# A change to a kernel

A Trainium2 kernel in raw Bass. Each change is traced through the code before it is run; then its result is given, and at the end why.

## The inputs

From the reference program:

~~~python
kernel_name = 'mk_decoder_preln_d1_seqx_r4_e0db53'
~~~

The reference program's inputs, by name, type and shape:

~~~text
x: float32 [64, 128, 512]
ctx_2048: float32 [64, 128, 512]
L0_attn_in_proj_w: float32 [2048, 512]
L0_attn_conv_w: float32 [1024, 1, 4]
L0_attn_conv_b: float32 [1024]
L0_attn_x_proj_w: float32 [160, 1024]
L0_attn_dt_proj_w: float32 [1024, 128]
L0_attn_dt_proj_b: float32 [1024]
L0_attn_A_log: float32 [1024, 16]
L0_attn_D: float32 [1024]
L0_attn_out_proj_w: float32 [512, 1024]
L0_xattn_w_in: float32 [384, 128]
L0_xattn_b_in: float32 [384]
L0_xattn_w_out: float32 [128, 128]
L0_xattn_b_out: float32 [128]
L0_xattn_w_ct: float32 [128, 128]
L0_xattn_b_ct: float32 [128]
L0_ffn_router_w: float32 [8, 512]
L0_ffn_down_w: float32 [8, 16, 512]
L0_ffn_up_w: float32 [8, 512, 16]
~~~

## The kernel

This version passes the check below. Parts that the changes do not touch are left out, as marked.

~~~python
import concourse.bass as bass
from concourse import mybir
from contextlib import ExitStack
def decoder_layer(nc, x_d, ctx_d, w_in_d, conv_w_d, conv_b_d, w_xt_d, w_xbc_d, w_dt_d, dt_b_d, a_log_d,
                  d_skip_d, w_outp_d, w_qk_d, b_qk_d, w_v_d, b_v_d, w_o_d, w_ct_d, b_ct_d,
                  w_router_d, w_down_d, w_up_d, ident_d, ident_bf_d, ident4_d, band_d, iota_d, out_d):
    F32, BF, U32 = mybir.dt.float32, mybir.dt.bfloat16, mybir.dt.uint32
    ALU, ACT, AX = mybir.AluOpType, mybir.ActivationFunctionType, mybir.AxisListType
    P = 128
    B, T, H = x_d.shape
    GB = 2
    NG = B // GB
    NT = GB * T
    KH = H // P
    I = w_outp_d.shape[1] * P
    NI = I // P
    NQ = NI // 2
    N = a_log_d.shape[2]
    KC = conv_w_d.shape[2]
    NHEAD, DH = 8, 16
    NJ = 2
    NE = w_router_d.shape[2]
    EPS = 1e-5
    NBLK = H // P
    WIN = 2 * P
# ... lines 26 to 35 left out
    PS_Y, PS_B, PS_ATT = 2, 3, 4
    NSPREAD = 6
    stack = ExitStack()
    with stack:
        def sb(name, shape, dt=F32):
            return stack.enter_context(nc.sbuf_tensor(name, shape, dt))
        def sem(name):
            return stack.enter_context(nc.semaphore(name))
# ... lines 44 to 47 left out
        w_xbc = sb("w_xbc", [P, NI, 2 * N])
# ... lines 49 to 63 left out
        ident = sb("ident", [P, P])
# ... lines 65 to 67 left out
        iota = sb("iota", [P, NE])
        neg_half = sb("neg_half", [P, GB])
        held = sb("held", [P, 2])
        x_res = sb("x_res", [P, GB, H])
        x_new = sb("x_new", [P, GB, H])
        x_att = sb("x_att", [P, GB, H])
        xt_a = sb("xt_a", [P, KH, NT])
        hc0 = sb("hc0", [P, NI, NT])
# ... lines 76 to 88 stand in the diff
        yz = sb("yz", [P, NI, NT])
        probs_mem = sb("probs_mem", [P, 4 * 4 * WIN])
        qk = sb("qk", [P, 4, H])
        o_sb = sb("o_sb", [P, NJ, H])
        rden = sb("rden", [P, NBLK * NHEAD])
        xb = sb("xb", [P, H])
        enc = sb("enc", [P, H])
        v_aug = sb("v_aug", [P, NBLK, NHEAD, 32])
        nmax = sb("nmax", [P, NBLK, NJ, P])
        eps = sb("eps", [P, 1])
        zeros = sb("zeros", [P, 2 * GB])
        ln_sum = {k: sb("ln_sum_" + k, [P, GB]) for k in "ate"}
# ... lines 101 to 107 stand in the diff
                size *= d
            v = mem[:, at:at + size]
            if len(dims) == 1:
                return v
            names = "abcd"[:len(dims)]
# ... lines 113 to 124 stand in the diff
        x_in, xres_in, x_out, enc_in = sem("x_in"), sem("xres_in"), sem("x_out"), sem("enc_in")
        win_in = [sem(f"win_in_{k}") for k in range(2)]
        const_done, setup_done, a_exp = sem("const_done"), sem("setup_done"), sem("a_exp")
        da_reset, st_open, bo_ps, bo_done, att_zero = sem("da_reset"), sem("st_open"), sem("bo_ps"), sem("bo_done"), sem("att_zero")
        ln_stat, ln_aggr, ln_eps, ln_rstd, ln_shift, ln_out = [
            {k: sem(f"{what}_{k}") for k in "ate"} for what in ("ln_stat", "ln_aggr", "ln_eps", "ln_rstd", "ln_shift", "ln_out")]
        xt_ps = {k: sem("xt_ps_" + k) for k in "ae"}
        xt_done = {k: sem("xt_done_" + k) for k in "ae"}
        hin_ps, gin_ps, tap3_done, tap_done, conv_done, u_done, gate_done, gate_act = [
            sem(k) for k in ("hin_ps", "gin_ps", "tap3_done", "tap_done", "conv_done", "u_done", "gate_done", "gate_act")]
        ts_ps, ts_done, bc_ps, bc_made, bc_out, da_zeroed = [
            sem(k) for k in ("ts_ps", "ts_done", "bc_ps", "bc_made", "bc_out", "da_zeroed")]
        bc_in = [sem(f"bc_in_{r}") for r in range(RS)]
        dt_ps, z_done, sp_abs, sp_exp, sp_ln, sp_one, sp_c, sp_d, dt_done, du_done = [
            sem(k) for k in ("dt_ps", "z_done", "sp_abs", "sp_exp", "sp_ln", "sp_one", "sp_c", "sp_d", "dt_done", "du_done")]
        da_done, dbx_done, h_done, hcd_done, hcp_done, hc_used = [
            sem(k) for k in ("da_done", "dbx_done", "h_done", "hcd_done", "hcp_done", "hc_used")]
        skip_done, y_done, ytr_ps, yz_done, outp_ps, x1_done = [
            sem(k) for k in ("skip_done", "y_done", "ytr_ps", "yz_done", "outp_ps", "x1_done")]
# ... lines 144 to 157 stand in the diff
                    (w_o, w_o_d), (w_ct, w_ct_d), (b_ct, b_ct_d), (w_router, w_router_d),
                    (w_down, w_down_d), (w_up, w_up_d), (ident, ident_d), (ident_bf, ident_bf_d), (ident4, ident4_d),
                    (band, band_d), (iota, iota_d)]
# ... lines 161 to 168 left out
        def reached(engine, semaphore, count):
            if not (isinstance(count, int) and count <= 0):
                engine.wait_ge(semaphore, count)
        @block.sync
        def _(sp):
# ... lines 174 to 189 left out
            def iteration(g, cur, nxt, p1, p2):
# ... lines 191 to 204 left out
                if p2:
                    sp.wait_ge(x3_done, (g - 1) * GB)
                    sp.dma_start(rows(out_d, g - 2), x_att[:]).then_inc(x_out, 16)
                if nxt:
                    sp.wait_ge(hin_ps, j * NQ + 1)
                    piece(1, 2)
                    sp.wait_ge(hin_ps, j * NQ + 2)
                    piece(0, 3)
                    sp.wait_ge(gin_ps, j * NQ + 1)
                    piece(1, 4)
                    sp.wait_ge(hin_ps, j * NQ + 3)
# ... lines 216 to 218 left out
                if nxt:
                    sp.wait_ge(gin_ps, j * NQ + 2)
                    piece(1, 6)
# ... lines 222 to 229 stand in the diff
                    reached(sp, x2_done, g * GB)
                    sp.dma_start(x_res[:], rows(x_d, g)).then_inc(xres_in, 16)
# ... lines 232 to 234 left out
            with nc.Fori(2, NG - 2, 2, engines=bass.OrderedEngineSet([sp.engine])) as g:
# ... lines 236 to 241 left out
            sp.wait_ge(x_out, NG * 16)
        @block.gpsimd
        def _(pool):
# ... lines 245 to 254 stand in the diff
                                        ALU.pow).then_inc(ln_rstd[use], n)
            def times_b(g, s):
                ic, r = s // RS, s % RS
                q = ic // 2
                if s % (2 * RS) == 0:
                    pool.wait_ge(du_done, g * NQ + q + 1)
# ... lines 261 to 263 left out
                nc.gpsimd.tensor_tensor(
# ... lines 265 to 267 left out
                    bc[:, r, 0:2, :], ALU.mult).then_inc(dbx_done, 1)
# ... lines 269 to 404 left out
        def _(act):
            act.wait_ge(w_loaded, ALL_W)
            nc.scalar.activation(a_neg[:], a_neg[:], ACT.Exp).then_inc(a_exp, 1)
            act.wait_ge(bo_ps, 1)
            nc.scalar.copy(w_o[0:32, 0, :], ps[0:32, 0, 0:P]).then_inc(bo_done, 1)
# ... lines 410 to 416 stand in the diff
                    act.wait_ge(dt_done, g * NQ + ic // 2 + 1)
                if (s - DAR) % SG in DVE_C:
                    reached(act, hcd_done, g * NDC + dvc(s - DAR + 1) if s >= DAR else (g - 1) * NDC + dvc(s - DAR + SG + 1))
                    nc.scalar.copy(ps[:, s % DAR, :].rearrange("p (k t) -> p k t", t=T)[:, :, 0:1],
                                   zeros[:].rearrange("p (k o) -> p k o", o=1)).then_inc(da_reset, 1)
                act.wait_ge(h_done, g * SG + s + 1)
                for n in (2 * r, 2 * r + 1):
                    nc.scalar.activation(
                        ps[:, s % DAR, (n % 2) * NT:(n % 2 + 1) * NT].rearrange("p (b t) -> p b t", b=GB)[:, :, 1:T],
                        delta[:, ic, :].rearrange("p (b t) -> p b t", b=GB)[:, :, 1:T], ACT.Exp,
                        scale=a_neg[:, ic, n:n + 1]).then_inc(da_done, 1)
# ... lines 428 to 431 left out
            def squares(use, g, b):
                i = g * GB + b
                if use == "a":
                    reached(act, yz_done, (g - 1) * NI)
                    reached(act, gate_done, g * NQ)
                    if b:
                        act.wait_ge(ln_aggr["a"], i)
                src = {"a": x_new, "t": x_res, "e": x_att}[use]
                act.wait_ge({"a": ln_stat["a"], "t": x1_done, "e": x2_done}[use], i + 1)
                nc.scalar.activation({"a": ps[:, PS_B, :], "t": ps[:, PS_ATT + b, :], "e": enc[:]}[use], src[:, b, :], ACT.Square,
                                     scale=-float(H), bias=ln_sum[use][:, b:b + 1],
                                     accum_out=ln_var[use][:, b:b + 1]).then_inc(ln_aggr[use], 1)
# ... lines 444 to 447 left out
            def normalise(use, g, b, dst, src, done):
                act.wait_ge(ln_shift[use], g * GB + b + 1)
                nc.scalar.activation(dst, src[:, b, :], ACT.Identity, scale=ln_rs[use][:, b:b + 1],
                                     bias=ln_nm[use][:, b:b + 1]).then_inc(done, 1)
# ... lines 452 to 459 left out
            def step_size(j, q):
                reached(act, du_done, (j - 1) * NQ + q + 1)
                reached(act, da_done, ((j - 1) * SG + 2 * RS * (q + 1)) * 2)
                act.wait_ge(dt_ps, j * NQ + q + 1)
                for a in range(2):
# ... lines 465 to 488 stand in the diff
                nc.scalar.activation(skip[:, ic % 2, :], u[:, ic, :], ACT.Identity,
                                     scale=d_skip[:, ic:ic + 1]).then_inc(skip_done, 1)
            def y_back(g, ic):
                if ic == 0:
                    reached(act, outp_ps, g * GB)
                act.wait_ge(ytr_ps, g * NI + ic + 1)
                nc.scalar.copy(yz[:, ic, :], ps[:, PS_B, 0:NT]).then_inc(yz_done, 1)
            def transposed(use, count, dst, bank):
                act.wait_ge(xt_ps[use], count)
                nc.scalar.copy(dst.rearrange("p a t -> p (a t)"), ps[:, bank, :]).then_inc(xt_done[use], 1)
            def tap3(j, q):
                act.wait_ge(hin_ps, j * NQ + q + 1)
                for a in range(2):
                    ic = 2 * q + a
                    reached(act, u_done, (j - 1) * NQ + q + 1)
                    nc.scalar.activation(hc0[:, ic, :], ps[:, PS_B, a * NT:(a + 1) * NT], ACT.Identity,
                                         scale=conv_w[:, ic, KC - 1:KC], bias=conv_b[:, ic:ic + 1]).then_inc(tap3_done, 1)
# ... lines 506 to 511 left out
            def gate_raw(j, q):
                reached(act, y_done, (j - 1) * NI + 2 * q + 2)
                act.wait_ge(gin_ps, j * NQ + q + 1)
                nc.scalar.copy(gate_t[:, :, 2 * q * P:(2 * q + 2) * P],
                               ps[:, PS_B, :].rearrange("p (b c) -> p b c", b=GB)).then_inc(gate_done, 1)
            def gate_silu(g, h):
                act.wait_ge(gate_done, g * NQ + 2 * h + 2)
                z = gate_t[:, :, 4 * h * P:4 * (h + 1) * P]
                nc.scalar.activation(z, z, ACT.Silu).then_inc(gate_act, 1)
            def ts_copy(j):
                act.wait_ge(ts_ps, j + 1)
# ... lines 523 to 530 stand in the diff
                transposed("a", j * 2 + k + 1, xt_a[:, 2 * k:2 * k + 2, :], PS_B)
            def attention(g, p2, b, what, n=0):
                i = (g - 1) * GB + b
                if what == "qk":
                    act.wait_ge(qk_ps, i * 4 + n + 1)
                    nc.scalar.activation(qk[:, n, :], ps[:, PS_ATT + n % 2, :], ACT.Identity,
                                         scale=0.25 if n < 2 else 1.0, bias=b_qk[:, n:n + 1]).then_inc(qk_done, 1)
                elif what == "v":
                    act.wait_ge(v_ps, i + 1)
                    nc.scalar.copy(v_aug[:, :, :, 0:DH].rearrange("p k h d -> p (k h) d"),
                                   ps[:, PS_ATT, :].rearrange("p (a d) -> p a d", d=DH)).then_inc(v_done, 1)
                elif what == "exp":
                    if b == 0 and n == 0 and p2:
                        act.wait_ge(x3_done, (g - 1) * GB)
                    act.wait_ge(st_ps, i * 4 + n // 2 + 1)
                    blk = n % 4
                    lo, hi, _ = window(blk)
                    nc.scalar.activation(probs[:, :, blk, lo:hi], ps[:, PS_ATT:PS_ATT + 4, (n % 2) * WIN + lo:(n % 2) * WIN + hi],
                                         ACT.Exp).then_inc(p_done, 1)
# ... lines 550 to 561 stand in the diff
                nc.scalar.activation(act_e, ps[:, PS_ATT + 2, 0:NT], ACT.Silu).then_inc(act_done, 1)
            def iteration(g, cur, nxt, p1, p2):
# ... lines 564 to 594 left out
                if p1:
# ... lines 596 to 602 stand in the diff
                    experts_x(g - 2, 1)
                if nxt:
                    squares("a", g + 1, 1)
# ... lines 606 to 617 left out
                if nxt:
# ... lines 619 to 625 stand in the diff
                if nxt:
# ... lines 627 to 642 left out
                if nxt:
# ... lines 644 to 650 stand in the diff
                    x_copy(j, 0)
# ... lines 652 to 665 left out
                    attention(g, p2, 0, "exp", 0)
                    attention(g, p2, 0, "exp", 1)
                if cur:
                    decays(g, 23)
                    decays(g, 24)
                if p1:
                    attention(g, p2, 0, "exp", 2)
                    attention(g, p2, 0, "exp", 3)
                if cur:
# ... lines 675 to 693 left out
                    attention_x(g - 1, 1)
# ... lines 695 to 702 stand in the diff
                    attention(g, p2, 1, "qk", 0)
# ... lines 704 to 709 left out
                if p1:
# ... lines 711 to 718 stand in the diff
                    decays(g, 35)
# ... lines 720 to 735 left out
                if nxt:
                    u_silu(j, 0)
# ... lines 738 to 744 stand in the diff
                    skip_term(g, 6)
                if p1:
                    squares("e", g - 1, 0)
# ... lines 748 to 809 left out
                    attention(g, p2, 1, "o", 1)
# ... lines 811 to 847 stand in the diff
                    skip_term(j, 1)
# ... lines 849 to 860 left out
        def _(pe):
# ... lines 862 to 866 left out
            def transposed_x(g, k, cur, p1):
                j = g + 1
                if k == 0:
                    if p1:
                        pe.wait_ge(yz_done, g * NI)
                    if cur:
                        pe.wait_ge(gate_done, (g + 1) * NQ)
# ... lines 874 to 876 left out
                transposes("a", k, x_new, PS_B)
            def experts_in(g):
                pe.wait_ge(ln_out["e"], (g + 1) * GB)
# ... lines 880 to 889 stand in the diff
                    for b in range(GB):
                        at = (kk % 2) * NT + b * T
                        last = nc.tensor.transpose(ps[:, bank, at:at + T], xn[:, b, kk * P:(kk + 1) * P], ident[:])
# ... lines 893 to 912 left out
            def attention(g, p2, b, what, n=0):
# ... lines 914 to 956 left out
                elif what == "st":
# ... lines 958 to 967 left out
                    for a, blk in enumerate(blks):
                        lo, hi, at = window(blk)
# ... lines 970 to 976 left out
                elif what == "av":
                    pe.wait_ge(p_done, i * 8 + 4 * n + 4)
                    for kb in range(NBLK):
                        lo, hi, at = window(kb)
# ... lines 981 to 986 left out
                elif what == "den":
                    for j in range(NJ):
                        pe.wait_ge(o_done, i * 2 + j + 1)
                        for qb in range(NBLK):
                            last = nc.tensor.transpose(ps[:, PS_ATT + 2 + j, qb * P:(qb + 1) * P], o_sb[:, j, qb * P:(qb + 1) * P],
# ... lines 992 to 1003 stand in the diff
                    for j in range(NJ):
                        last = nc.tensor.matmul(ps[:, PS_ATT + 3, :], w_o[:, j, :], o_sb[:, j, :], start=(j == 0), stop=(j == 1))
                    last.then_inc(wo_ps, 1)
                else:
                    pe.wait_ge(enc_used, i + 1)
                    nc.tensor.matmul(ps[:, PS_ATT + 2, :], w_ct[:], o_sb[:, 0, :], start=True, stop=True).then_inc(ct_ps, 1)
# ... lines 1010 to 1067 left out
            def gate_in(j, q, cur):
# ... lines 1069 to 1073 left out
                elif q == 2:
                    if cur:
                        pe.wait_ge(yz_done, (j - 1) * NI + 7)
                    pe.wait_ge(z_done, j * NI + 6)
                else:
                    pe.wait_ge(z_done, (j + 1) * NI)
# ... lines 1080 to 1085 left out
            def ts_in(j, cur):
                if cur:
                    pe.wait_ge(yz_done, (j - 1) * NI + 5)
                pe.wait_ge(u_done, (j + 1) * NQ)
                for ic in range(NI):
                    last = nc.tensor.matmul(ps[:, PS_B, 0:NT], w_xt[:, ic, :], u[:, ic, :], start=(ic == 0), stop=(ic == NI - 1))
                last.then_inc(ts_ps, 1)
# ... lines 1093 to 1100 stand in the diff
                    if cur:
                        pe.wait_ge(yz_done, (j - 1) * NI + 6)
                    pe.wait_ge(bc_made, j + 1)
                elif q < 3:
                    pe.wait_ge(z_done, j * NI + 2 * q)
                else:
                    pe.wait_ge(gate_done, j * NQ + 3)
# ... lines 1108 to 1321 left out
            iteration(NG, False, False, True, True)
            iteration(NG + 1, False, False, False, True)
# ... lines 1324 to 1330 stand in the diff
            nc.vector.memset(ps[:, 0:DAR, :].rearrange("p s (n t) -> p s n t", t=T)[:, :, :, 0:1], 0.0).then_inc(da_zeroed, 1)
# ... lines 1332 to 1334 left out
            def hold():
                nc.vector.tensor_copy(held[:, 0:1], neg_half[:, 0:1])
            def shift(use, g, b):
                dve.wait_ge(ln_rstd[use], g * GB + b + 1)
# ... lines 1339 to 1356 stand in the diff
                    nc.vector.tensor_tensor(du[:, q % 2, :], z, u[:, 2 * q:2 * q + 2, :].rearrange("p a t -> p (a t)"),
                                            ALU.mult).then_inc(du_done, 1)
            def times_c(g, s):
                dve.wait_ge(h_done, H0 + 1 + g * SG + s)
                nc.vector.tensor_tensor(ring[:, s % RING, :], ps[:, s % DAR, :],
                                        bc[:, s % RS, 2:4, :].rearrange("p a t -> p (a t)"),
                                        ALU.mult).then_inc(hcd_done, 1)
            def y_step(g, ic):
# ... lines 1365 to 1367 left out
                nc.vector.tensor_tensor(yg[:, ic % 2], ps[:, PS_Y, 0:NT].rearrange("p (b c) -> p b c", b=GB),
                                        gate_t[:, :, ic * P:(ic + 1) * P], ALU.mult).then_inc(y_done, 1)
# ... lines 1370 to 1387 left out
            def attention(g, b, what, n=0):
                i = (g - 1) * GB + b
                if what == "max":
                    dve.wait_ge(s_ps, i * 4 + n + 1)
                    nc.vector.tensor_reduce(
                        nmax[:, n].rearrange("p j (a r) -> p a j r", r=32)[:, :, :, DH],
                        ps[:, PS_ATT:PS_ATT + 4, 0:NJ * NEAR].rearrange("p a (j w) -> p a j w", j=NJ),
                        AX.X, ALU.max, negate=True).then_inc(max_done, 1)
                elif what == "addq":
                    for j in range(NJ):
                        dve.wait_ge(shift_ps, i * 2 + j + 1)
                        nc.vector.tensor_tensor(qk[:, j, :], ps[:, PS_ATT + j, :], qk[:, j, :], ALU.add).then_inc(q_done, 1)
                elif what == "rden":
                    dve.wait_ge(den_ps, i + 1)
                    nc.vector.reciprocal(rden[:].rearrange("p (j a) -> p j a", j=NJ), ps[:, PS_ATT + 2:PS_ATT + 4, DH:512:32]).then_inc(rden_done, 1)
                elif what == "on":
                    for j in range(NJ):
                        dve.wait_ge(rrep_ps, i * 2 + j + 1)
                        nc.vector.tensor_tensor(o_sb[:, j, :], ps[:, PS_ATT + 2 + j, :], o_sb[:, j, :], ALU.mult).then_inc(on_done, 1)
                elif what == "enc":
                    dve.wait_ge(enc_in, (i + 1) * 16)
                    dve.wait_ge(wo_ps, i + 1)
                    nc.vector.scalar_tensor_tensor(o_sb[:, 0, :], ps[:, PS_ATT + 3, :], 0.0, enc[:],
                                                   ALU.max, ALU.mult).then_inc(enc_used, 1)
                else:
                    dve.wait_ge(ct_ps, i + 1)
                    if b == 0:
# ... lines 1415 to 1475 stand in the diff
                dve.wait_ge(tap3_done, j * NI + (ic // 2) * 2 + 2)
                for s in range(1, KC):
                    if s > 1:
                        dve.wait_ge(tap_done, (j * NI + ic) * 2 + s - 1)
                    nc.vector.scalar_tensor_tensor(acc[:, :, s:T], src[:, :, 0:T - s],
                                                   conv_w[:, ic, KC - 1 - s:KC - s], acc[:, :, s:T],
                                                   ALU.mult, ALU.add).then_inc(tap_done if s < KC - 1 else conv_done, 1)
            def iteration(g, cur, nxt, p1, p2):
# ... lines 1484 to 1561 left out
                if cur:
                    soft_step(1, g, 2)
# ... lines 1564 to 1569 stand in the diff
                if nxt:
# ... lines 1571 to 1576 left out
                if cur:
                    times_c(g, 25)
                    scan(g, 26)
# ... lines 1580 to 1585 stand in the diff
                if p1:
                    attention(g, 0, "rden")
                if cur:
                    soft_step(4, g, 2)
# ... lines 1590 to 1615 left out
                    attention(g, 1, "max", 0)
# ... lines 1617 to 1623 stand in the diff
                    conv(j, 4)
# ... lines 1625 to 1639 left out
                if cur:
# ... lines 1641 to 1643 left out
                    scan(g, 43)
# ... lines 1645 to 1653 stand in the diff
                    conv(j, 7)
# ... lines 1655 to 1685 left out
                if nxt:
                    soft_step(1, j, 0)
                if cur:
# ... lines 1689 to 1703 stand in the diff
                    soft_step(3, j, 1)
# ... lines 1705 to 1717 left out
def kernel(**inputs):
# ... lines 1719 to 1723 left out
    P, DH, NHEAD, NJ = 128, 16, 8, 2
# ... lines 1725 to 1751 left out
    feeds = {
# ... lines 1753 to 1766 left out
        "ident": np.eye(P, dtype=np.float32), "ident_bf": np.eye(P).astype(bf), "ident4": np.tile(np.eye(32), (4, 4)).astype(bf), "band": band.astype(bf),
        "iota": np.tile(np.arange(8, dtype=np.float32), (P, 1)),
# ... lines 1769 to 1776 left out
~~~

## The check

Each version is built for the chip and then run in the instruction-level simulator with its race detector on. The run must end, and the outputs must be finite and agree with the reference within bounds. A version can fail by a data race, a semaphore race, a deadlock, NaN or inf, wrong values, a read of memory that it has not written, or a refusal by the build. The simulator fills memory that was never written with NaN and refuses most reads of bytes that still belong to an earlier tile.

## Change 1, to the kernel above

~~~diff
--- before.py
+++ after.py
@@ -76,13 +76,12 @@
         u = sb("u", [P, NI, NT])
         gate_t = sb("gate_t", [P, GB, I])
         ts = sb("ts", [P, NT])
-        bc_sb = sb("bc_sb", [2 * N, NT])
+        bc_sb = sb("bc_sb", [P, NT // 4])
         bc = sb("bc", [P, RS, 4, NT])
         delta = sb("delta", [P, NI, NT])
         du = sb("du", [P, 2, 2 * NT])
-        soft = sb("soft", [P, 2 * NT])
-        tmp = sb("tmp", [P, 2 * NT])
-        lnv = sb("lnv", [P, 2 * NT])
+        soft = sb("soft", [P, 4 * NT])
+        tmp = sb("tmp", [P, 4 * NT])
         ring = sb("ring", [P, RING, 2 * NT])
         skip = sb("skip", [P, 2, NT])
         yg = sb("yg", [P, 2, GB, P])
@@ -101,7 +100,7 @@
         ln_var = {k: sb("ln_var_" + k, [P, GB]) for k in "ate"}
         ln_nm = {k: sb("ln_nm_" + k, [P, GB]) for k in "ate"}
         ln_rs = {k: sb("ln_rs_" + k, [P, GB]) for k in "ate"}
-        small = sb("small", [P, 8 * 16 * GB])
+        small = sb("small", [P, 128])
         def part(mem, at, *dims):
             size = 1
             for d in dims:
@@ -113,12 +112,11 @@
             return v.rearrange("p (" + " ".join(names) + ") -> p " + " ".join(names),
                                **dict(zip(names, dims)))
         probs = part(probs_mem, 0, 4, NBLK, WIN)
-        rden_rep = part(probs_mem, 0, NBLK * NHEAD * 32)
         xn_e = part(probs_mem, 0, GB, H)
         xt_e = part(probs_mem, GB * H, KH, NT)
         act_e = part(probs_mem, 2 * GB * H, NT)
         gated = part(probs_mem, 2 * GB * H + NT, NT)
-        g_rep = part(probs_mem, 2 * GB * H + 2 * NT, GB, NE, 16)
+        gate_e = small[:, 68:68 + GB * NE].rearrange("p (b e) -> p b e", b=GB)
         bc_d = nc.dram_tensor("bc_rows", (RS, 4 * NT), F32, kind="Internal").ap()
         ps = stack.enter_context(nc.psum_tensor("ps", [P, 8, 512], F32))
         w_loaded = sem("w_loaded")
@@ -144,14 +142,14 @@
         xb_done, qk_ps, qk_done, v_ps, v_done = [sem(k) for k in ("xb_done", "qk_ps", "qk_done", "v_ps", "v_done")]
         s_ps, max_done, shift_ps, q_done, st_ps, p_done, o_ps, o_done = [
             sem(k) for k in ("s_ps", "max_done", "shift_ps", "q_done", "st_ps", "p_done", "o_ps", "o_done")]
-        den_ps, rden_done, rden_wide, rrep_ps, on_done, wo_ps, enc_used, ct_ps, x2_done = [
-            sem(k) for k in ("den_ps", "rden_done", "rden_wide", "rrep_ps", "on_done", "wo_ps", "enc_used", "ct_ps", "x2_done")]
-        down_ps, act_done, logit_ps, small_done, lexp_done, gate_step, grep_done, gt_ps, gated_done, up_ps, x3_done = [
-            sem(k) for k in ("down_ps", "act_done", "logit_ps", "small_done", "lexp_done", "gate_step", "grep_done",
+        den_ps, rden_done, rrep_ps, on_done, wo_ps, enc_used, ct_ps, x2_done = [
+            sem(k) for k in ("den_ps", "rden_done", "rrep_ps", "on_done", "wo_ps", "enc_used", "ct_ps", "x2_done")]
+        down_ps, act_done, logit_ps, small_done, lexp_done, gate_set, gt_ps, gated_done, up_ps, x3_done = [
+            sem(k) for k in ("down_ps", "act_done", "logit_ps", "small_done", "lexp_done", "gate_set",
                              "gt_ps", "gated_done", "up_ps", "x3_done")]
         H0 = DAR
         U0 = RING
-        NSMALL = 13 - 4 + GB
+        NSMALL = 6 + 2 * GB
         resident = [(conv_w, conv_w_d), (conv_b, conv_b_d), (w_xt, w_xt_d),
                     (w_xbc, w_xbc_d), (w_dt, w_dt_d), (dt_b, dt_b_d), (a_neg, a_log_d), (d_skip, d_skip_d),
                     (w_outp, w_outp_d), (w_qk, w_qk_d), (b_qk, b_qk_d), (w_v, w_v_d), (b_v, b_v_d),
@@ -222,8 +220,10 @@
                     sp.wait_ge(hin_ps, j * NQ + 4)
                     piece(0, 7)
                     sp.wait_ge(bc_made, j + 1)
-                    sp.dma_start(bc_d.rearrange("r (k t) -> (r k) t", k=4), bc_sb[:]).then_inc(bc_out, 16)
-                    sp.wait_ge(bc_out, (j + 1) * 16)
+                    for c in range(4):
+                        sp.dma_start(bc_d.rearrange("r (k t) -> (r k) t", k=4)[:, c * (NT // 4):(c + 1) * (NT // 4)],
+                                     bc_sb[2 * N * c:2 * N * (c + 1), :]).then_inc(bc_out, 16)
+                    sp.wait_ge(bc_out, (j + 1) * 64)
                     for r in range(NSPREAD):
                         spread(j, r)
                 if cur:
@@ -245,10 +245,11 @@
             nc.gpsimd.memset(neg_half[:], -0.5).then_inc(const_done, 1)
             nc.gpsimd.memset(eps[:], EPS).then_inc(const_done, 1)
             nc.gpsimd.memset(zeros[:], 0.0).then_inc(const_done, 1)
+            nc.gpsimd.memset(small[:, 84:128], -1.0).then_inc(const_done, 1)
             nc.gpsimd.memset(v_aug[:, :, :, DH + 1:32], 0.0).then_inc(att_zero, 1)
             nc.gpsimd.memset(v_aug[:, :, :, DH:DH + 1], 1.0).then_inc(att_zero, 1)
             nc.gpsimd.memset(nmax[:], 0.0).then_inc(att_zero, 1)
-            pool.wait_ge(const_done, 3)
+            pool.wait_ge(const_done, 4)
             def rstd(use, g, b, n=1):
                 pool.wait_ge(ln_eps[use], g * GB + b + n)
                 nc.gpsimd.tensor_tensor(ln_rs[use][:, b:b + n], ln_rs[use][:, b:b + n], neg_half[:, 0:n],
@@ -410,7 +411,7 @@
             act.wait_ge(bo_done, 1)
             act.wait_ge(setup_done, 2)
             act.wait_ge(da_zeroed, 1)
-            act.wait_ge(const_done, 3)
+            act.wait_ge(const_done, 4)
             def decays(g, s):
                 ic, r = s // RS, s % RS
                 if s % (2 * RS) == 0:
@@ -465,24 +466,22 @@
                     ic = 2 * q + a
                     nc.scalar.activation(delta[:, ic, :], ps[:, PS_B, a * NT:(a + 1) * NT], ACT.Identity,
                                          bias=dt_b[:, ic:ic + 1]).then_inc(z_done, 1)
-            def soft_exp(g, q):
-                pq = g * NQ + q
-                reached(act, sp_c, pq)
-                reached(act, sp_ln, pq)
-                act.wait_ge(z_done, g * NI + 2 * q + 2)
-                nc.scalar.activation(soft[:], delta[:, 2 * q:2 * q + 2, :].rearrange("p a t -> p (a t)"), ACT.Abs).then_inc(sp_abs, 1)
-                act.wait_ge(sp_abs, pq + 1)
+            def soft_exp(g, h):
+                pp = g * 2 + h
+                reached(act, dt_done, pp * 2)
+                act.wait_ge(z_done, g * NI + 4 * h + 4)
+                nc.scalar.activation(soft[:], delta[:, 4 * h:4 * h + 4, :].rearrange("p a t -> p (a t)"), ACT.Abs).then_inc(sp_abs, 1)
+                act.wait_ge(sp_abs, pp + 1)
                 nc.scalar.activation(soft[:], soft[:], ACT.Exp, scale=-1.0).then_inc(sp_exp, 1)
-            def soft_one(g, q):
-                pq = g * NQ + q
-                act.wait_ge(sp_exp, pq + 1)
-                reached(act, sp_d, pq)
+            def soft_one(g, h):
+                pp = g * 2 + h
+                act.wait_ge(sp_exp, pp + 1)
+                reached(act, sp_d, pp * 2)
                 nc.scalar.activation(tmp[:], soft[:], ACT.Identity, bias=1.0).then_inc(sp_one, 1)
-            def soft_ln(g, q):
-                pq = g * NQ + q
-                act.wait_ge(sp_exp, pq + 1)
-                reached(act, dt_done, pq)
-                nc.scalar.activation(lnv[:], soft[:], ACT.Ln, bias=1.0).then_inc(sp_ln, 1)
+            def soft_ln(g, h):
+                pp = g * 2 + h
+                act.wait_ge(sp_c, pp * 2 + 2)
+                nc.scalar.activation(soft[:], soft[:], ACT.Ln, bias=1.0).then_inc(sp_ln, 1)
             def skip_term(g, ic):
                 act.wait_ge(u_done, g * NQ + ic // 2 + 1)
                 reached(act, hc_used, U0 + g * SG + (ic - 2) * RS + 2)
@@ -523,8 +522,8 @@
                 nc.scalar.copy(ts[:], ps[:, PS_B, 0:NT]).then_inc(ts_done, 1)
             def bc_rows(j):
                 act.wait_ge(bc_ps, j + 1)
-                reached(act, bc_out, j * 16)
-                nc.scalar.copy(bc_sb[:], ps[0:2 * N, PS_B, 0:NT]).then_inc(bc_made, 1)
+                reached(act, bc_out, j * 64)
+                nc.scalar.copy(bc_sb[:], ps[:, PS_B, 0:NT // 4]).then_inc(bc_made, 1)
             def experts_x(g, k):
                 transposed("e", g * 2 + k + 1, xt_e[:, 2 * k:2 * k + 2, :], PS_ATT + 2 + k)
             def x_copy(j, k):
@@ -550,12 +549,8 @@
                 elif what == "o":
                     act.wait_ge(o_ps, i * 2 + n + 1)
                     nc.scalar.copy(o_sb[:, n, :], ps[:, PS_ATT, :]).then_inc(o_done, 1)
-                else:
-                    act.wait_ge(rden_done, i + 1)
-                    nc.scalar.copy(rden_rep.rearrange("p (a r) -> p a r", r=32),
-                                   rden[:].rearrange("p (a r) -> p a r", r=1).to_broadcast([P, NBLK * NHEAD, 32])).then_inc(rden_wide, 1)
             def router_exp(g):
-                act.wait_ge(small_done, g * NSMALL + 2 + GB)
+                act.wait_ge(small_done, g * NSMALL + 2)
                 nc.scalar.activation(small[:, 64:64 + GB * NE], small[:, 64:64 + GB * NE], ACT.Exp).then_inc(lexp_done, 1)
             def experts_silu(g):
                 act.wait_ge(down_ps, g + 1)
@@ -596,7 +591,7 @@
                     squares("t", g - 1, 0)
                     variance("t", g - 1, 0)
                 if cur:
-                    soft_exp(g, 2)
+                    soft_exp(g, 1)
                     decays(g, 8)
                     decays(g, 9)
                 if p2:
@@ -619,7 +614,7 @@
                     variance("a", g + 1, 0)
                 if cur:
                     decays(g, 12)
-                    soft_one(g, 2)
+                    soft_one(g, 1)
                 if p1:
                     attention(g, p2, 0, "qk", 1)
                     attention(g, p2, 0, "qk", 2)
@@ -644,7 +639,7 @@
                     x_norm(j, 1)
                 if cur:
                     decays(g, 17)
-                    soft_ln(g, 2)
+                    soft_ln(g, 1)
                 if p1:
                     variance("t", g - 1, 1)
                 if nxt:
@@ -695,8 +690,6 @@
                 if cur:
                     decays(g, 30)
                     decays(g, 31)
-                if p1:
-                    attention(g, p2, 0, "wide")
                 if nxt:
                     tap3(j, 1)
                 if p1:
@@ -711,8 +704,6 @@
                     attention(g, p2, 1, "qk", 2)
                 if cur:
                     decays(g, 33)
-                    soft_exp(g, 3)
-                    soft_one(g, 3)
                     skip_term(g, 5)
                     decays(g, 34)
                     y_back(g, 2)
@@ -738,7 +729,6 @@
                     u_silu(j, 1)
                 if cur:
                     gate_silu(g, 1)
-                    soft_ln(g, 3)
                     decays(g, 40)
                     decays(g, 41)
                     y_back(g, 3)
@@ -811,37 +801,30 @@
                 if cur:
                     decays(g, 57)
                     decays(g, 58)
-                if p1:
-                    attention(g, p2, 1, "wide")
                 if nxt:
                     step_size(j, 0)
                 if cur:
                     decays(g, 59)
-                if nxt:
-                    soft_exp(j, 0)
-                if cur:
                     decays(g, 60)
                 if nxt:
                     step_size(j, 1)
                 if cur:
                     decays(g, 61)
                 if nxt:
-                    soft_one(j, 0)
                     step_size(j, 2)
                 if cur:
                     decays(g, 62)
                     y_back(g, 6)
                 if nxt:
+                    soft_exp(j, 0)
+                    gate_raw(j, 2)
+                    soft_one(j, 0)
+                if p1:
+                    squares("e", g - 1, 1)
+                if cur:
+                    decays(g, 63)
+                if nxt:
                     soft_ln(j, 0)
-                    soft_exp(j, 1)
-                    gate_raw(j, 2)
-                    soft_one(j, 1)
-                if p1:
-                    squares("e", g - 1, 1)
-                if cur:
-                    decays(g, 63)
-                if nxt:
-                    soft_ln(j, 1)
                 if p1:
                     variance("e", g - 1, 1)
                 if nxt:
@@ -880,10 +863,11 @@
                 for k in range(2):
                     transposes("e", k, xn_e, PS_ATT + 2 + k)
             def experts_gate(g):
-                pe.wait_ge(grep_done, g + 1)
+                pe.wait_ge(gate_set, g + 1)
                 for b in range(GB):
                     last = nc.tensor.transpose(ps[:, PS_ATT + 3, b * T:(b + 1) * T],
-                                               g_rep[:, b].rearrange("p e i -> p (e i)"), ident[:])
+                                               gate_e[:, b, :].rearrange("p (e i) -> p e i", i=1)
+                                               .to_broadcast([P, NE, 16]), ident[:])
                 last.then_inc(gt_ps, 1)
             def transposes(use, k, xn, bank):
                 for kk in (2 * k, 2 * k + 1):
@@ -992,12 +976,13 @@
                                                        ident[:])
                     last.then_inc(den_ps, 1)
                 elif what == "rep":
-                    pe.wait_ge(rden_wide, i + 1)
+                    pe.wait_ge(rden_done, i + 1)
                     for j in range(NJ):
                         for qb in range(NBLK):
                             at = (j * NBLK + qb) * 4
                             last = nc.tensor.transpose(ps[:, PS_ATT + 2 + j, qb * P:(qb + 1) * P],
-                                                       rden_rep[:, 32 * at:32 * at + P], ident[:])
+                                                       rden[:, at:at + 4].rearrange("p (a r) -> p a r", r=1)
+                                                       .to_broadcast([P, 4, 32]), ident[:])
                         last.then_inc(rrep_ps, 1)
                 elif what == "wo":
                     pe.wait_ge(on_done, i * 2 + 2)
@@ -1093,8 +1078,10 @@
             def bc_in_rows(j):
                 pe.wait_ge(ts_done, j + 1)
                 for ic in range(NI):
-                    last = nc.tensor.matmul(ps[0:2 * N, PS_B, 0:NT], w_xbc[:, ic, :], u[:, ic, :],
-                                            start=(ic == 0), stop=(ic == NI - 1))
+                    for c in range(4):
+                        last = nc.tensor.matmul(ps[2 * N * c:2 * N * (c + 1), PS_B, 0:NT // 4], w_xbc[:, ic, :],
+                                                u[:, ic, c * (NT // 4):(c + 1) * (NT // 4)],
+                                                start=(ic == 0), stop=(ic == NI - 1), skip_group_check=True)
                 last.then_inc(bc_ps, 1)
             def dt_in(j, q, cur):
                 if q == 0:
@@ -1324,7 +1311,7 @@
         @block.vector
         def _(dve):
             dve.wait_ge(a_exp, 1)
-            dve.wait_ge(const_done, 3)
+            dve.wait_ge(const_done, 4)
             nc.vector.tensor_scalar(a_neg[:], a_neg[:], -1.0, None, ALU.mult).then_inc(setup_done, 1)
             nc.vector.tensor_scalar(b_qk[:, 0:NJ], b_qk[:, 0:NJ], 0.25, None, ALU.mult).then_inc(setup_done, 1)
             dve.wait_ge(bo_done, 1)
@@ -1339,18 +1326,19 @@
                 nc.vector.tensor_scalar(ln_nm[use][:, b:b + 1], ln_sum[use][:, b:b + 1], ln_rs[use][:, b:b + 1], -1.0 / H,
                                         ALU.mult, ALU.mult).then_inc(ln_shift[use], 1)
             def soft_step(s, g, q):
-                pq = g * NQ + q
+                pq, pp = g * NQ + q, g * 2 + q // 2
                 z = delta[:, 2 * q:2 * q + 2, :].rearrange("p a t -> p (a t)")
+                at = slice((q % 2) * 2 * NT, (q % 2 + 1) * 2 * NT)
                 if s == 1:
-                    dve.wait_ge(sp_one, pq + 1)
-                    nc.vector.scalar_tensor_tensor(tmp[:], tmp[:], 1.0, soft[:], ALU.subtract, ALU.subtract).then_inc(sp_c, 1)
+                    dve.wait_ge(sp_one, pp + 1)
+                    nc.vector.scalar_tensor_tensor(tmp[:, at], tmp[:, at], 1.0, soft[:, at], ALU.subtract, ALU.subtract).then_inc(sp_c, 1)
                 elif s == 2:
                     dve.wait_ge(sp_c, pq + 1)
-                    nc.vector.scalar_tensor_tensor(z, z, 0.0, tmp[:], ALU.max, ALU.subtract).then_inc(sp_d, 1)
+                    nc.vector.scalar_tensor_tensor(z, z, 0.0, tmp[:, at], ALU.max, ALU.subtract).then_inc(sp_d, 1)
                 elif s == 3:
                     dve.wait_ge(sp_d, pq + 1)
-                    dve.wait_ge(sp_ln, pq + 1)
-                    nc.vector.tensor_tensor(z, z, lnv[:], ALU.add).then_inc(dt_done, 1)
+                    dve.wait_ge(sp_ln, pp + 1)
+                    nc.vector.tensor_tensor(z, z, soft[:, at], ALU.add).then_inc(dt_done, 1)
                 else:
                     dve.wait_ge(dt_done, pq + 1)
                     dve.wait_ge(u_done, pq + 1)
@@ -1415,61 +1403,43 @@
                         reached(dve, x_out, (g - 1) * 16)
                     nc.vector.scalar_tensor_tensor(x_att[:, b, :], ps[:, PS_ATT + 2, :], b_ct[:], x_res[:, b, :],
                                                    ALU.add, ALU.add, accum_out=ln_sum["e"][:, b:b + 1]).then_inc(x2_done, 1)
-            lg = small[:, 0:GB * NE].rearrange("p (b e) -> p b e", b=GB)
-            top = small[:, 32:32 + GB * NE].rearrange("p (b e) -> p b e", b=GB)
-            ex = small[:, 64:64 + GB * NE].rearrange("p (b e) -> p b e", b=GB)
-            tot, rtot = small[:, 96:96 + GB], small[:, 100:100 + GB]
-            idx = small[:, 128:128 + GB * NE].bitcast(U32).rearrange("p (b e) -> p b e", b=GB)
-            idf = small[:, 160:160 + 2 * GB].rearrange("p (b s) -> p b s", b=GB)
-            eq = small[:, 168:168 + 2 * GB * NE].rearrange("p (b s e) -> p b s e", b=GB, s=2)
-            wt = small[:, 208:208 + GB * NE].rearrange("p (b e) -> p b e", b=GB)
-            wt_rep = small[:, 208:208 + GB * NE].rearrange("p (b e o) -> p b e o", b=GB, o=1)
+            mx, tot, rtot = small[:, 0:GB], small[:, GB:2 * GB], small[:, 2 * GB:3 * GB]
+            top = small[:, 8:8 + GB * NE].rearrange("p (b e) -> p b e", b=GB)
+            ex = small[:, 24:24 + GB * NE].rearrange("p (b e) -> p b e", b=GB)
+            left = small[:, 40:40 + GB * 14].rearrange("p (b e) -> p b e", b=GB)
+            two = small[:, 84:84 + GB * NE].rearrange("p (b e) -> p b e", b=GB)
+            wt = small[:, 100:100 + GB * 14].rearrange("p (b e) -> p b e", b=GB)
             def router(j, part):
                 def after(k):
                     dve.wait_ge(small_done, j * NSMALL + k)
+                lg = ps[:, PS_ATT + 3, 0:GB * NE].rearrange("p (b e) -> p b e", b=GB)
                 if part == 0:
                     dve.wait_ge(logit_ps, j + 1)
-                    nc.vector.tensor_copy(lg, ps[:, PS_ATT + 3, 0:GB * NE].rearrange("p (b e) -> p b e", b=GB)).then_inc(small_done, 1)
+                    nc.vector.tensor_reduce(mx, lg, AX.X, ALU.max).then_inc(small_done, 1)
                     after(1)
-                    hold()
-                    for b in range(GB):
-                        nc.vector.max(top[:, b, :], lg[:, b, :]).then_inc(small_done, 1)
-                    after(1 + GB)
-                    nc.vector.tensor_tensor(ex, ps[:, PS_ATT + 3, 0:GB * NE].rearrange("p (b e) -> p b e", b=GB),
-                                            top[:, :, 0:1].to_broadcast([P, GB, NE]), ALU.subtract).then_inc(small_done, 1)
+                    nc.vector.tensor_tensor(ex, lg, mx.rearrange("p (b o) -> p b o", o=1).to_broadcast([P, GB, NE]),
+                                            ALU.subtract).then_inc(small_done, 1)
                     return
-                n = 2 + GB
                 dve.wait_ge(lexp_done, j + 1)
                 nc.vector.tensor_reduce(tot, ex, AX.X, ALU.add).then_inc(small_done, 1)
-                after(n + 1)
+                after(3)
                 nc.vector.reciprocal(rtot, tot).then_inc(small_done, 1)
-                after(n + 2)
-                nc.vector.tensor_tensor(wt, ex, rtot.rearrange("p (b o) -> p b o", o=1).to_broadcast([P, GB, NE]),
+                after(4)
+                nc.vector.tensor_tensor(wt[:, :, 0:NE], ex, rtot.rearrange("p (b o) -> p b o", o=1).to_broadcast([P, GB, NE]),
                                         ALU.mult).then_inc(small_done, 1)
-                after(n + 3)
+                after(5)
                 hold()
                 for b in range(GB):
-                    nc.vector.max(top[:, b, :], wt[:, b, :])
-                nc.vector.tensor_copy(held[:, 1:2], neg_half[:, 0:1]).then_inc(small_done, 1)
-                after(n + 4)
+                    nc.vector.max(top[:, b, :], wt[:, b, 0:NE]).then_inc(small_done, 1)
+                after(5 + GB)
+                nc.vector.tensor_copy(two[:, :, 0:2], top[:, :, 0:2]).then_inc(small_done, 1)
+                after(6 + GB)
                 hold()
                 for b in range(GB):
-                    nc.vector.max_index(idx[:, b, :], top[:, b, :], wt[:, b, :])
-                nc.vector.tensor_copy(held[:, 1:2], neg_half[:, 0:1]).then_inc(small_done, 1)
-                after(n + 5)
-                nc.vector.tensor_copy(idf, idx[:, :, 0:2]).then_inc(small_done, 1)
-                after(n + 6)
-                for s in range(2):
-                    last = nc.vector.tensor_tensor(
-                        eq[:, :, s, :], iota[:].rearrange("p (o e) -> p o e", o=1).to_broadcast([P, GB, NE]),
-                        idf[:, :, s:s + 1].to_broadcast([P, GB, NE]), ALU.is_equal)
-                last.then_inc(small_done, 1)
-                after(n + 7)
-                nc.vector.tensor_tensor(eq[:, :, 0, :], eq[:, :, 0, :], eq[:, :, 1, :], ALU.add).then_inc(gate_step, 1)
-                dve.wait_ge(gate_step, j * 2 + 1)
-                nc.vector.tensor_tensor(wt, wt, eq[:, :, 0, :], ALU.mult).then_inc(gate_step, 1)
-                dve.wait_ge(gate_step, j * 2 + 2)
-                nc.vector.tensor_copy(g_rep, wt_rep.to_broadcast([P, GB, NE, 16])).then_inc(grep_done, 1)
+                    nc.vector.match_replace(out=left[:, b, :], in_to_replace=two[:, b, :], in_values=wt[:, b, :],
+                                            imm_value=0.0).then_inc(small_done, 1)
+                after(6 + 2 * GB)
+                nc.vector.tensor_tensor(gate_e, wt[:, :, 0:NE], left[:, :, 0:NE], ALU.subtract).then_inc(gate_set, 1)
             def conv(j, ic):
                 acc = hc0[:, ic, :].rearrange("p (b t) -> p b t", b=GB)
                 src = ps[:, PS_B, (ic % 2) * NT:(ic % 2 + 1) * NT].rearrange("p (b t) -> p b t", b=GB)
@@ -1564,6 +1534,8 @@
                     scan(g, 21)
                     scan(g, 22)
                     soft_step(2, g, 2)
+                    soft_step(1, g, 3)
+                    soft_step(2, g, 3)
                     scan(g, 23)
                     scan(g, 24)
                     times_c(g, 23)
@@ -1580,6 +1552,7 @@
                     y_step(g, 2)
                     scan(g, 27)
                     soft_step(3, g, 2)
+                    soft_step(3, g, 3)
                     scan(g, 28)
                     times_c(g, 28)
                     scan(g, 29)
@@ -1617,7 +1590,6 @@
                 if cur:
                     y_step(g, 3)
                     scan(g, 38)
-                    soft_step(1, g, 3)
                 if p1:
                     attention(g, 1, "max", 1)
                 if nxt:
@@ -1645,9 +1617,7 @@
                     scan(g, 44)
                     times_c(g, 44)
                     scan(g, 45)
-                    soft_step(2, g, 3)
                     scan(g, 46)
-                    soft_step(3, g, 3)
                     soft_step(4, g, 3)
                 if nxt:
                     conv(j, 6)
@@ -1689,15 +1659,15 @@
                     scan(g, 61)
                 if nxt:
                     soft_step(2, j, 0)
+                    soft_step(1, j, 1)
+                    soft_step(2, j, 1)
                 if p1:
                     attention(g, 1, "x2")
                 if cur:
                     scan(g, 62)
                 if nxt:
                     soft_step(3, j, 0)
-                    soft_step(1, j, 1)
                     soft_step(4, j, 0)
-                    soft_step(2, j, 1)
                 if cur:
                     scan(g, 63)
                 if nxt:
~~~

### Trace

1. The diff, in order.
- Buffers: `bc_sb` becomes [P, NT//4]; `soft` and `tmp` double; `lnv` goes; `small` shrinks to 128 columns; `rden_rep` and `g_rep` go; `gate_e` = `small[:, 68:84]` with GB=2, NE=8.
- Semaphores: `rden_wide`, `gate_step` and `grep_done` go; `gate_set` arrives; `NSMALL` = 6+2·GB = 10.
- sync: four DMAs into `bc_d`, with a wait of (j+1)·64.
- gpsimd: a memset of `small[:, 84:128]`; `const_done` is waited for at 4.
- ACT: `soft_exp`, `soft_one` and `soft_ln` work on a half h (two q). `bc_rows` copies 128 partitions. The "wide" copy goes. The calls for q=2,3 become one call each with h=1, and those for q=0,1 one call with h=0.
- PE: broadcast transposes from `gate_e` and `rden`; `bc_in_rows` writes four partition blocks of PS_B.
- DVE: `soft_step` on slices, the router rewritten with `match_replace`, and `soft_step(1..3, *, 1 or 3)` moved.

2. `bc` path. `s // RS`, SG=64 and NI=8 give RS=8, so 2N = 4·RS = 32. The matmuls for c=0..3 write partitions 32c..32c+31, columns 0:NT/4. Does one block's `start` clear another's partial sum? The Trainium skill's PSUM page clears `has_written` per bank and 32-partition quadrant, and each c has its own quadrant, so the groups are independent. The ACT copy reads exactly those 128 partitions after `bc_ps`. Each DMA takes `bc_sb[32c:32c+32]` to its own column range. Four increments of 16 make 64, and only the full count is waited for, so partial completions cannot pass it. `reached(act, bc_out, j * 64)` guards the rewrite.

3. `const_done`: neg_half, eps, zeros and the small memset make four increments, and all three printed waits use 4.

4. Removal of "wide". `rden` is written by DVE with `rden_done`, and PE waits `rden_done` i+1. The slice `rden[:, at:at+4]` widened to [4, 32] gives 128 columns, with at at most 28. Partition stays dim 0.

5. Softplus buffers. `soft_exp` waits `dt_done` pp·2, so every reader of the earlier half's `soft` is finished. `soft_one` waits `sp_d` pp·2 before it rewrites `tmp`. `soft_ln` overwrites `soft` in place and waits `sp_c` at pp·2+2, so both DVE reads of `soft` are done. The data are safe; the question moves to whether these waits can be met in queue order.

6. Half 0, at the end of an iteration. ACT: `decays(g, 61)`, `step_size(j, 2)`, `decays(g, 62)`, `y_back(g, 6)`, `soft_exp(j, 0)`, `gate_raw(j, 2)`, `soft_one(j, 0)`, `squares("e", g-1, 1)`, `decays(g, 63)`, `soft_ln(j, 0)`. DVE: `soft_step(1, j, 0)`, `scan(g, 61)`, `soft_step(2, j, 0)`, `soft_step(1, j, 1)`, `soft_step(2, j, 1)`, x2, `scan(g, 62)`, `soft_step(3, j, 0)`.
 Can `soft_step(1, j, 0)` now wait for something DVE issues later? It needs `step_size(j, 2)`, `decays(g, 62)`, `y_back(g, 6)` and `gate_raw(j, 2)`. In the old order `soft_one(j, 1)` already stood behind all four, and its consumer `soft_step(1, j, 1)` followed scan 62, while the hunk prints everything from scan 61 to scan 63 with no `y_step` or `times_c`. What they need therefore lies before `soft_step(1, j, 0)`. `decays(g, 63)` needs scan 61, which precedes `soft_step(3, j, 0)`; x2 precedes it too. `soft_ln(j, 0)` needs `soft_step(1, j, 1)`, also ahead. No cycle here.

7. Half 1, in the first current group g=0. The count: each `soft_step(1, ...)` adds one to `sp_c`, so q=0,1,2,3 bring it to 1,2,3,4. `soft_ln(0, 1)` has pp=1 and waits `sp_c` ≥ 4, which is `soft_step(1, 0, 3)`.
 ACT order: `decays(g, 17)`, then `soft_ln(g, 1)` directly. Later come the decays up to 22, then `decays(g, 23)`.
 DVE order: `soft_step(1, g, 2)`, ..., `scan(g, 21)`, `scan(g, 22)`, `soft_step(2, g, 2)`, `soft_step(1, g, 3)`.
 Is the fourth `sp_c` increment reachable while ACT stands at `soft_ln`? DVE must first pass scans 21 and 22.

8. Could decays 21 and 22 have been issued before `soft_ln`? `decays(s)` waits `h_done` ≥ g·SG+s+1. `times_c` places scan(s) at H0+1+g·SG+s, with H0=DAR, and PS_Y=2 leaves at most banks 0 and 1 for the decay slots. So decays(21) needs at least scan(19) and decays(22) at least scan(20). Had they stood ahead of `decays(g, 17)`, they would wait for scans past 17, whose own decay factor had not been made. They must come after 17, and nothing stands between 17 and `soft_ln`, so they follow `soft_ln`.
 The body of `scan` and its wait are left out. Its factors are the values that `decays` writes to `ps[:, s % DAR, :]` with `da_done`; a scan that did not wait for them would race in the passing kernel.

9. The cycle: ACT at `soft_ln(0, 1)` waits for `sp_c`=4; DVE would give it after scans 21 and 22; those wait for `da_done` from decays 21 and 22; these sit behind `soft_ln` in ACT's FIFO. `sp_c` stops short of 4. The old `soft_ln(g, 2)` waited only for `sp_exp` and an older `dt_done`, so it was not in such a cycle. No other engine increments `sp_c` in the printed code.

10. Router. `mx`, `tot` and `rtot` take columns 0:6, `top` 8:24, `ex` 24:40, `left` 40:68, `gate_e` 68:84, `two` 84:100, `wt` 100:128, so they are disjoint. `two` keeps -1 in six places and `wt` has six -1 pads, so `match_replace` finds all eight. The counts 1, 2, 3, 4, 5, 7, 8, 10 agree with NSMALL=10.
 Yet `router_exp` still runs Exp on `small[:, 64:80]`, while the logits minus max are in `ex` = 24:40. On its first call, columns 68:80 have been written by nobody, since the memset covers 84:128 only. That is an unwritten read, and the exponent is never applied to `ex`. It is a second fault, but the router of group 0 belongs to the p2 stage, where the iteration index is 2.

11. Ranking. The cycle of step 9 is met in iteration 0, on every schedule, because it is made only of queue order and counts. The unwritten read of step 10 lies two iterations later and is never reached. Nothing printed makes a build refusal likely: PSUM writes are fp32, and each `two[:, b, :]` is eight wide. The forecast is a deadlock between ACT at `soft_ln(g, 1)` and DVE at its scans ahead of `soft_step(1, g, 3)`.

Verdict before the run: it deadlocks (chance of passing: 2 in 100).

### Result

The version was refused by the build.

~~~text
AssertionError: matmul: the stationary operand (lhsT) lowers to [[32, 128], [1, 4], [0, 32]], which must be a [K, M] pattern with exactly one free dimension (got 3 dims including the partition dim); slice or rearrange lhsT so its free dims merge (the compiler back end: "RHS AP can only have one free dimension")
  line 843, in decoder_layer: @block.tensor
  line 1302, in _: iteration(1, True, True, True, False)
  line 1202, in iteration: attention(g, p2, 0, "rep")
  line 983, in attention: last = nc.tensor.transpose(ps[:, PS_ATT + 2 + j, qb * P:(qb + 1) * P],
~~~

## Trying a fix

The `rep` transpose passes `rden[:, at:at + 4]` broadcast to [P, 4, 32] as stationary operand. It lowers to partition pair [32, 128] and two free dims, [1, 4] and [0, 32]; steps 1 and 0 cannot merge, and only one is allowed. The change made this by dropping `rden_rep`. `experts_gate` repeats the slip with [P, NE, 16]. Four transposes per block, each of one `rden` column repeated 32 times, need one free dim and start at partitions 0, 32, 64, 96. Blocks of 16 have no such starts, so DVE must write a flat `g_rep`, straight from the final subtraction. The faults of steps 9 and 10 stand behind the refusal: `soft_ln(g, 1)` must follow `decays(g, 24)`, and `router_exp` must use columns 24:40.

~~~diff
--- before.py
+++ after.py
@@ -117,5 +117,5 @@
         act_e = part(probs_mem, 2 * GB * H, NT)
         gated = part(probs_mem, 2 * GB * H + NT, NT)
-        gate_e = small[:, 68:68 + GB * NE].rearrange("p (b e) -> p b e", b=GB)
+        g_rep = part(probs_mem, 2 * GB * H + 2 * NT, GB, NE, 16)
         bc_d = nc.dram_tensor("bc_rows", (RS, 4 * NT), F32, kind="Internal").ap()
         ps = stack.enter_context(nc.psum_tensor("ps", [P, 8, 512], F32))
@@ -552,5 +552,5 @@
             def router_exp(g):
                 act.wait_ge(small_done, g * NSMALL + 2)
-                nc.scalar.activation(small[:, 64:64 + GB * NE], small[:, 64:64 + GB * NE], ACT.Exp).then_inc(lexp_done, 1)
+                nc.scalar.activation(small[:, 24:24 + GB * NE], small[:, 24:24 + GB * NE], ACT.Exp).then_inc(lexp_done, 1)
             def experts_silu(g):
                 act.wait_ge(down_ps, g + 1)
@@ -640,5 +640,4 @@
                 if cur:
                     decays(g, 17)
-                    soft_ln(g, 1)
                 if p1:
                     variance("t", g - 1, 1)
@@ -664,4 +663,5 @@
                     decays(g, 23)
                     decays(g, 24)
+                    soft_ln(g, 1)
                 if p1:
                     attention(g, p2, 0, "exp", 2)
@@ -812,4 +812,6 @@
                     decays(g, 61)
                 if nxt:
+                    soft_exp(j, 0)
+                    soft_one(j, 0)
                     step_size(j, 2)
                 if cur:
@@ -817,7 +819,5 @@
                     y_back(g, 6)
                 if nxt:
-                    soft_exp(j, 0)
                     gate_raw(j, 2)
-                    soft_one(j, 0)
                 if p1:
                     squares("e", g - 1, 1)
@@ -864,9 +864,8 @@
                     transposes("e", k, xn_e, PS_ATT + 2 + k)
             def experts_gate(g):
-                pe.wait_ge(gate_set, g + 1)
+                pe.wait_ge(gate_set, (g + 1) * GB)
                 for b in range(GB):
                     last = nc.tensor.transpose(ps[:, PS_ATT + 3, b * T:(b + 1) * T],
-                                               gate_e[:, b, :].rearrange("p (e i) -> p e i", i=1)
-                                               .to_broadcast([P, NE, 16]), ident[:])
+                                               g_rep[:, b].rearrange("p e i -> p (e i)"), ident[:])
                 last.then_inc(gt_ps, 1)
             def transposes(use, k, xn, bank):
@@ -981,7 +980,7 @@
                         for qb in range(NBLK):
                             at = (j * NBLK + qb) * 4
-                            last = nc.tensor.transpose(ps[:, PS_ATT + 2 + j, qb * P:(qb + 1) * P],
-                                                       rden[:, at:at + 4].rearrange("p (a r) -> p a r", r=1)
-                                                       .to_broadcast([P, 4, 32]), ident[:])
+                            for a in range(4):
+                                last = nc.tensor.transpose(ps[32 * a:32 * (a + 1), PS_ATT + 2 + j, qb * P:(qb + 1) * P],
+                                                           rden[:, at + a:at + a + 1].to_broadcast([P, 32]), ident[:])
                         last.then_inc(rrep_ps, 1)
                 elif what == "wo":
@@ -1440,5 +1439,9 @@
                                             imm_value=0.0).then_inc(small_done, 1)
                 after(6 + 2 * GB)
-                nc.vector.tensor_tensor(gate_e, wt[:, :, 0:NE], left[:, :, 0:NE], ALU.subtract).then_inc(gate_set, 1)
+                for b in range(GB):
+                    nc.vector.tensor_tensor(g_rep[:, b],
+                                            wt[:, b, 0:NE].rearrange("p (e i) -> p e i", i=1).to_broadcast([P, NE, 16]),
+                                            left[:, b, 0:NE].rearrange("p (e i) -> p e i", i=1).to_broadcast([P, NE, 16]),
+                                            ALU.subtract).then_inc(gate_set, 1)
             def conv(j, ic):
                 acc = hc0[:, ic, :].rearrange("p (b t) -> p b t", b=GB)
~~~

Both stationary operands now have one free dim, and `gate_set` counts GB per group. `soft_ln(g, 1)` stands after `decays(g, 24)`; its fourth `sp_c` needs only scans up to 22. `soft_one(j, 0)` returns to its old place before `step_size(j, 2)`, so `soft_step(1, j, 0)` no longer hangs on `gate_raw(j, 2)`. `g_rep` takes back its former columns in `probs_mem`. Risks: a zero-step stationary operand, `match_replace` itself, and queue order in left-out lines. A pass is more likely than not. Chance of passing: 66 in 100.

The patched version was refused by the build.

~~~text
DOES NOT COMPILE: (Matmult: I-7036)Source Kernel "kernel:"File "kernel.py",line 983 [INTERNAL_ERROR] [NCC_IBIR151] PSUM partition on transpose matrix multiplication outputs must be 0, got partition 32 instead!
[cut]
~~~

### A second try, on top of the first

The first try's patch fell short. Its cause held: the single-free-dim refusal is gone, but the remedy broke another rule. The compiler back end refuses line 983 at instruction I-7036: a transpose output must start at PSUM partition 0, and it got 32. That line is the loop's transpose into `ps[32 * a:32 * (a + 1), ...]`, and 32 is a = 1; 64 and 96 would follow. The rest of the message is cut. The rule concerns transposes. `bc_in_rows` has plain matmuls into blocks starting at 32c, so a matmul can supply the same rows: with `lhsT` one `rden` column repeated 32 times and `ident` moving, row m, column n holds `rden[n, at + a]`. The gate transposes start at partition 0 and can stay.

~~~diff
--- before.py
+++ after.py
@@ -981,6 +981,7 @@
                             at = (j * NBLK + qb) * 4
                             for a in range(4):
-                                last = nc.tensor.transpose(ps[32 * a:32 * (a + 1), PS_ATT + 2 + j, qb * P:(qb + 1) * P],
-                                                           rden[:, at + a:at + a + 1].to_broadcast([P, 32]), ident[:])
+                                last = nc.tensor.matmul(ps[32 * a:32 * (a + 1), PS_ATT + 2 + j, qb * P:(qb + 1) * P],
+                                                        rden[:, at + a:at + a + 1].to_broadcast([P, 32]), ident[:],
+                                                        start=True, stop=True)
                         last.then_inc(rrep_ps, 1)
                 elif what == "wo":
~~~

The output-partition rule named transposes, and these are now plain matmuls, each opened and closed by itself, so no partial sum can be lost. Multiplying by `ident` adds only zeros to each value while `rden` is finite. The increment stays on the last matmul of each j. The back end named no fault in the a = 0 instruction, which has the same repeated column. What remains are faults the refusals hid: queue order in left-out lines and `match_replace`. Chance of passing: 70 in 100.

The patched version passed the check.

The pass confirms that the widened `rden` column builds as a matmul operand, and that the build accepts the patched version, which was not run on a chip. It cures the fault; `rep` keeps the change's aim of no `rden_rep` and no ACT copy. The gate takes the buffer `g_rep` back, but DVE's final subtractions write it, so its separate copy stays gone. No run tested the moves of `soft_ln(g, 1)`, `soft_exp(j, 0)` and `soft_one(j, 0)` alone.

"Blocks of 16 have no such starts": every second one has, at 0, 32, 64, 96.

"DVE must write a flat `g_rep`": another engine that reaches SBUF, such as ACT, could write it.

"must follow `decays(g, 24)`": after `decays(g, 22)` suffices by the trace's account. That account, and so the first try's fault "of step 9", rests on the left-out body of `scan`, a guess there.

## Why change 1 failed

The message supplies the deciding rule: the stationary operand is [K, M] with exactly one free dimension. The Trainium skill's TensorE page gives a transpose as `in.T @ identity`, so the data is that operand. Before the change, `rden_rep[:, 32 * at:32 * at + P]` and each `g_rep[:, b]` were contiguous runs, which merge into one free dimension.

On a chip. The build refuses this version, so no program exists and nothing reaches a chip.

The trace in hindsight. Step 4 went wrong. It wrote that the slice "widened to [4, 32] gives 128 columns" and closed with "Partition stays dim 0". The element count and the partition dim were tested, but not the number of free dims left after lowering. No step tested `gate_e`'s operand as a stationary pattern either. Step 1 also lists one move too many: `soft_step(3, j, 1)` stays where it was; this has no part in the refusal. Step 11's claim that nothing made a build refusal likely rested on this.

The cycle of steps 7 to 9 was never run: the build refused first, and the patched version had already moved `soft_ln(g, 1)`. The pass neither confirms nor refutes it.

Step 10's stale `router_exp` range is a second fault by the printed code, though no run showed it; the patched version uses columns 24:40. Its unwritten range is too small: columns 64:68 belong to `left`, written only after `lexp_done`, so all of 64:80 is unwritten at the first call.

To carry over. When the stationary operand of a matmul or transpose becomes another view, such as a `to_broadcast` in place of a materialised replica, lower that operand to its [step, count] pairs and check that its free dims merge into one. If the operation is then split into partition blocks, check where its output may start: the build refused a transpose output at partition 32 and accepted a matmul there.
